# A change to a kernel

A Trainium2 kernel in raw Bass. Each change is traced through the code before it is run; then its result is given, and at the end why.

## The inputs

From the reference program:

~~~python
kernel_name = 'mk_adj_preln_d1_adj_r2_1c3452'
~~~

The reference program's inputs, by name, type and shape:

~~~text
x: float32 [2048, 256]
adj: int32 [2048, 2048]
nodemask: int32 [2048]
L0_gnn_h_target: float32 [2048, 256]
L0_gnn_ln1_scale: float32 [256]
L0_gnn_ln1_bias: float32 [256]
L0_gnn_Wq: float32 [256, 256]
L0_gnn_bq: float32 [256]
L0_gnn_Wk: float32 [256, 256]
L0_gnn_bk: float32 [256]
L0_gnn_Wv: float32 [256, 256]
L0_gnn_bv: float32 [256]
L0_gnn_Wo: float32 [256, 256]
L0_gnn_bo: float32 [256]
L0_gnn_ln2_scale: float32 [256]
L0_gnn_ln2_bias: float32 [256]
L0_gnn_W1: float32 [256, 1024]
L0_gnn_W2: float32 [1024, 256]
~~~

## The kernel

This version passes the check below. Parts that the changes do not touch are left out, as marked.

~~~python
from contextlib import ExitStack
import concourse.bass as bass
from concourse import mybir
F32 = mybir.dt.float32
F32R = mybir.dt.float32r
BF16 = mybir.dt.bfloat16
I32 = mybir.dt.int32
ACT = mybir.ActivationFunctionType
ALU = mybir.AluOpType
AX_X = mybir.AxisListType.X
P = 128
HEADS = 8
HD = 32
EPS = 1e-5
SAFE = 60.0
# ... lines 16 to 22 stand in the diff
def graph_attention(nc, x, adj, nodemask, h_target, ln1_scale, ln1_bias, Wq, bq, Wk, bk, Wv, bv, Wo, bo,
                    ln2_scale, ln2_bias, W1, W2, out):
    S, D = x.shape
    FF = W1.shape[1]
    NCH = S // CHUNK
    ST = S // P
    DC = D // P
    FC = FF // P
    GROUPS = D // P
    PER = P // HD
    PAIRS = PER // 2
    UG = ST * PAIRS
    UNITS = GROUPS * UG
    AUX = 3 * HD
    KROWS = AUX + 2
    QSCALE = float(HD) ** -0.5
    STACKS = 16 * 3 * PER
# ... lines 40 to 45 stand in the diff
    def add_index(g, i, pair):
        return g * OPS + max(ADDED.index(i) - 1, 0) * PAIRS + pair
    x_rows = x.rearrange("(n p) d -> p n d", p=P)
    ht_rows = h_target.rearrange("(n p) d -> p n d", p=P)
    out_rows = out.rearrange("(n p) d -> p n d", p=P)
    adj_rows = adj.rearrange("(n p) s -> n p s", p=P)
    ht_saved = nc.dram_tensor("ht_saved", [S, D], F32).ap()
    hts_rows = ht_saved.rearrange("(n p) d -> p n d", p=P)
    ctx_saved = nc.dram_tensor("ctx_saved", [D, S], F32).ap()
    sums_saved = nc.dram_tensor("sums_saved", [HEADS, S], F32).ap()
    inverse_saved = nc.dram_tensor("inverse_saved", [HEADS, S], F32).ap()
    with ExitStack() as ctx:
        def sb(name, shape, dt, scope=ctx):
            return scope.enter_context(nc.sbuf_tensor(name, shape, dt))
        def sem(name):
            return ctx.enter_context(nc.semaphore(name))
        slot = [ctx.enter_context(nc.psum_tensor(f"slot{i}", [P, 2, CHUNK], F32)) for i in range(SLOTS)]
        acc = ctx.enter_context(nc.psum_tensor("acc", [P, 2, CHUNK], F32))
        side = ctx.enter_context(nc.psum_tensor("side", [P, 2, CHUNK], F32))
# ... lines 65 to 73 stand in the diff
        kbias = sb("kbias", [P, GROUPS], F32)
        qbias = sb("qbias", [P, GROUPS], F32)
        vmean = sb("vmean", [P, GROUPS], F32)
# ... lines 77 to 81 left out
        kmax = sb("kmax", [P, GROUPS], F32)
        nmax = sb("nmax", [P, GROUPS], F32)
        bound = sb("bound", [P, 1], F32)
# ... lines 85 to 92 stand in the diff
        early = att.enter_context(ExitStack())
        xs = sb("xs", [P, ST, D], F32, early)
        sb("even_halves", [P, 2, ST, CHUNK], BF16, early)
        w_raw = sb("w_raw", [P, 3, DC, D], F32, early)
        wk_hi = sb("wk_hi", [P, DC, D], F32R, early)
        wk_lo = sb("wk_lo", [P, DC, D], F32R, early)
# ... lines 99 to 104 left out
        qst = sb("qst", [P, 2, HEADS, CHUNK], F32R, att)
        maskT = sb("maskT", [P, 2, ST, CHUNK], BF16, att)
        rows = sb("rows", [P, TILES, D], F32, att)
        with ExitStack() as parts:
            late_hi = sb("late_hi", [P, DC, CHUNK], F32R, parts)
            late_lo = sb("late_lo", [P, DC, CHUNK], F32R, parts)
# ... lines 111 to 117 stand in the diff
            proj_odd = sb("proj_odd", [P, GROUPS, CHUNK], F32, early2)
            proj_hi_odd = sb("proj_hi_odd", [P, GROUPS, CHUNK], F32, early2)
            rT_hi = sb("rT_hi", [P, DC, CHUNK], F32R, early2)
            rT_lo = sb("rT_lo", [P, DC, CHUNK], F32R, early2)
            rows_first = sb("rows_first", [P, TILES, D], F32, early2)
            node_row = sb("node_row", [P, S], BF16, early2)
# ... lines 124 to 126 left out
            shift_s = sb("shift_s", [P, ST, 1], F32, early2)
        probs = sb("probs", [P, RING, 2, CHUNK], F32, att)
        psum2 = sb("added", [P, PAIRS, 2, CHUNK], F32, att)
# ... lines 130 to 141 stand in the diff
        g_lo = sb("g_lo", [P, FC, CHUNK], F32R, ffn)
        dT = sb("dT", [P, DC, CHUNK], F32, ffn)
        cT = sb("cT", [P, DC, CHUNK], F32, ffn)
        cT_hi = sb("cT_hi", [P, DC, CHUNK], F32R, ffn)
        cT_lo = sb("cT_lo", [P, DC, CHUNK], F32R, ffn)
        mean_part = sb("mean_part", [P, DC, CHUNK], F32, ffn)
# ... lines 148 to 166 left out
        w1_lo = sb("w1_lo", [P, DC, FF], F32R, ffn)
        w2_hi = sb("w2_hi", [P, FC, D], F32R, ffn)
        w2_lo = sb("w2_lo", [P, FC, D], F32R, ffn)
        sb("odd_mask", [P, ST, CHUNK], BF16, ffn)
        w1_raw = sb("w1_raw", [P, DC, FF], F32, ffn)
        w2_raw = w1_raw[:].rearrange("p c n -> p (c n)").rearrange("p (f d) -> p f d", f=FC)
# ... lines 173 to 178 stand in the diff
        pool_made = sem("pool_made")
        keys_oned = sem("keys_oned")
# ... lines 181 to 194 left out
        k_projected = sem("k_projected")
# ... lines 196 to 199 left out
        k_stacked = sem("k_stacked")
# ... lines 201 to 203 left out
        k_norm_max = sem("k_norm_max")
# ... lines 205 to 211 left out
        projected = sem("projected")
# ... lines 213 to 216 left out
        stacked = sem("stacked")
        q_zeroed = sem("q_zeroed")
# ... lines 219 to 227 left out
        q_copied = sem("q_copied")
        max_adj_in = sem("max_adj_in")
        max_tested = sem("max_tested")
        max_scored = sem("max_scored")
        max_masked = sem("max_masked")
        max_taken = sem("max_taken")
        max_col = sem("max_col")
        max_turned = sem("max_turned")
        max_split = sem("max_split")
        max_stacked = sem("max_stacked")
        scored = sem("scored")
        masked = sem("masked")
        exped = sem("exped")
        used = sem("used")
        added = sem("added")
        context_done = sem("context_done")
        closed = sem("closed")
        evacuated = sem("evacuated")
        saved = sem("saved")
# ... lines 247 to 275 left out
        gate = {n: sem(f"gate_{n}") for n in ("sp", "pool", "dve", "pe")}
# ... lines 277 to 317 left out
        def cols(c):
            return bass.ds(c * CHUNK, CHUNK)
# ... lines 320 to 330 left out
        KBUF = [(proj, proj_hi), (proj_odd, proj_hi_odd)]
        qst_flat = qst[:].rearrange("p b h t -> p (b h) t")
        mask_flat = maskT[:].rearrange("p b i t -> p (b i) t")
        def qpart(c):
            return (1 - c % 2) * HEADS
        @block.sync
        def _(sp):
            def after(semaphore, value):
                sp.wait_ge(semaphore, value)
                sp.sem_inc(gate["sp"], 1)
            def turn_mask(c, t, par):
                after(adj_in, 16 * (c * TILES + t + 1))
                if isinstance(c, int) and c == 0:
                    dst = mask_flat[:, 0:ST, t * P:(t + 1) * P]
                else:
                    dst = mask_flat[:, bass.ds(par * ST, ST), t * P:(t + 1) * P]
                sp.dma_start_transpose(dst, adj_raw[:]).then_inc(mask_turned, 16)
            def keep_rows(src, c):
                after(norm_t, (c + 1) * LN_STEPS)
                sp.dma_start(hts_rows[:, of_chunk(c), :], src[:]).then_inc(ht_kept, 16)
            def stack_queries(c):
                after(split_lo, c + 1)
                base = HEADS if isinstance(c, int) else sp.snap(qpart(c))
                for j in range(PER):
                    for part in range(3):
# ... lines 356 to 358 left out
                        sp.dma_start(qst_flat[HD * part:HD * part + HD, heads, :].bitcast(F32),
                                     src[HD * j:HD * j + HD, :, :]).then_inc(stacked, 16)
                heads = slice(base, base + HEADS) if isinstance(c, int) else bass.ds(base, HEADS)
                dst = qst_flat[AUX:KROWS, heads, :].bitcast(F32).rearrange("r h t -> r (h t)")
                sp.dma_start(dst.rearrange("r (k z) -> r k z", z=ZROW),
                             zeros[:, None, :].to_broadcast([2, HEADS * CHUNK // ZROW, ZROW])
                             ).then_inc(q_zeroed, 16)
            def load_flag():
                return sp.value_load(flag[0:1, 0:1], min_val=0, max_val=1)
            def find_maximum(c, general):
# ... lines 369 to 380 stand in the diff
                    for t in range(TILES):
                        for part in range(2):
                            sp.dma_start(
                                qst_flat[AUX + part:AUX + part + 1, bass.ds(qpart(c), HEADS),
                                         t * P:(t + 1) * P].bitcast(F32),
                                mrow[t * HEADS:(t + 1) * HEADS, part, :].bitcast(F32)).then_inc(max_stacked, 16)
                with sp.Else():
                    sp.sem_inc(q_copied, 16 * (HEADS // 2))
# ... lines 389 to 397 stand in the diff
                sp.wait_ge(inverted, INV * (part + 1))
                sp.dma_start(packed(inverse_saved, part), sums[:, places(part)]).then_inc(inverses_out, 16)
# ... lines 400 to 412 left out
            for c in range(NCH):
                turn_mask(0, c, 0)
                sp.wait_ge(k_split_lo, c + 1)
                whole, hi = KBUF[c % 2]
                for j in range(PER):
                    for part in range(3):
                        src = whole if part == 1 else hi
                        sp.dma_start(kst[HD * part:HD * part + HD, j::PER, c * CHUNK:(c + 1) * CHUNK].bitcast(F32),
                                     src[HD * j:HD * j + HD, :, :]).then_inc(k_stacked, 16)
            keep_rows(rows_first, 0)
            stack_queries(0)
            sp.sem_inc(saved, 32)
            sp.wait_ge(flag_ready, 2)
            general = load_flag()
            sp.sem_inc(flag_read, 1)
            find_maximum(0, general)
            def front(c):
                after(norms, c)
                after(max_turned, c)
                sp.dma_start(rows[:], ht_rows[:, of_chunk(c), :]).then_inc(rows_in, 16)
# ... lines 433 to 452 stand in the diff
            sp.wait_ge(norms, NCH)
            sp.wait_ge(ht_kept, 16 * NCH)
            sp.wait_ge(mask_turned, 16 * TILES * NCH)
            sp.wait_ge(scored, c * UNITS + 1)
            sp.wait_ge(masked, c * UNITS + SLOTS + 1)
            sp.dma_start(wo_raw[:], Wo.rearrange("(c p) n -> p c n", p=P)).then_inc(w3_in, 16)
            sp.dma_start(w1_raw[:], W1.rearrange("(c p) n -> p c n", p=P)).then_inc(w3_in, 16)
            sp.wait_ge(saved, 32 * (c * GROUPS + 1))
# ... lines 461 to 497 left out
        def _(pool):
            def after(semaphore, value):
                pool.wait_ge(semaphore, value)
                pool.sem_inc(gate["pool"], 1)
            def load_adj(c, t, first=False):
                if not first:
                    after(mask_turned, 16 * (c * TILES + t))
                pool.dma_start(adj_raw[:], adj_rows[bass.ds(c * TILES + t, 1)].rearrange("o p s -> (o p) s")
                               ).then_inc(adj_in, 16)
# ... lines 507 to 523 left out
            for c in range(NCH):
# ... lines 525 to 531 left out
                if c:
                    whole, hi = KBUF[(c - 1) % 2]
# ... lines 534 to 538 left out
            whole, hi = KBUF[(NCH - 1) % 2]
            pool.wait_ge(k_split_hi, NCH)
            nc.gpsimd.tensor_tensor(whole[:].bitcast(F32R), whole[:], hi[:], ALU.subtract).then_inc(k_split_lo, 1)
            def turned_lo(c, hi, lo):
                pool.wait_ge(hi_ready, c + 1)
                nc.gpsimd.tensor_tensor(lo, turned_full, hi.bitcast(F32), ALU.subtract).then_inc(lo_ready, 1)
            def queries_lo(c):
                pool.wait_ge(squared, c + 1)
                pool.wait_ge(split_hi, c + 1)
                nc.gpsimd.tensor_tensor(proj[:].bitcast(F32R), proj[:], proj_hi[:], ALU.subtract
# ... lines 549 to 562 stand in the diff
            pool.wait_ge(flag_ready, 2)
            general = pool.value_load(flag[0:1, 0:1], min_val=0, max_val=1)
            pool.sem_inc(flag_read, 1)
            after(mask_turned, 16 * TILES)
            find_maximum(0, general)
            def add_up(c, g, i, pair):
# ... lines 569 to 571 left out
                pool.wait_ge(exped, c * UNITS + (g * ST + i) * PAIRS + pair + 1)
                if i == ADDED[1]:
                    after(closed, c * GROUPS + g + 1)
                    nc.gpsimd.tensor_tensor(psum2[:, pair], at(ADDED[0]), at(i), ALU.add).then_inc(added, 1)
                else:
                    after(added, k - PAIRS + 1 + 1)
                    nc.gpsimd.tensor_tensor(psum2[:, pair], psum2[:, pair], at(i), ALU.add).then_inc(added, 1)
# ... lines 579 to 586 stand in the diff
                    for i in ADDED[1:]:
                        for pair in range(PAIRS):
                            add_up(c, g, i, pair)
                        if (g, i) in todo:
                            todo[g, i]()
            def weight_lo(k):
                dst, src, hi = ((wo_lo, wo_raw[:], wo_hi), (w1_lo, w1_raw[:], w1_hi), (w2_lo, w2_raw, w2_hi))[k]
                pool.wait_ge(w3_hi, k + 1)
                nc.gpsimd.tensor_tensor(dst[:], src, hi[:].bitcast(F32), ALU.subtract).then_inc(w3_lo, 1)
            pool.sem_inc(added, 1)
            with pool.Fori(0, NCH - 1) as c:
                chunk(c, False)
                after(flag_ready, 2 * (c + 1) + 2)
                general = pool.value_load(flag[0:1, 0:1], min_val=0, max_val=1)
# ... lines 601 to 640 left out
        def _(act):
# ... lines 642 to 654 left out
            def source_out(c):
                whole, hi = KBUF[c % 2]
# ... lines 657 to 667 left out
            for c in range(NCH):
# ... lines 669 to 677 left out
                nc.scalar.copy(rT_hi[:], turned_full).then_inc(k_hi, 1)
            source_out(NCH - 1)
            def queries_affine(c, hi, first=False):
                act.wait_ge(turned, c + 1)
                if first:
                    act.wait_ge(k_lo, NCH)
                    act.wait_ge(v_projected, NCH)
                else:
                    act.wait_ge(ht_kept, 16 * (c + 1))
                    act.wait_ge(stacked, STACKS * c)
                    act.wait_ge(max_stacked, 16 * 2 * TILES * c)
                affine(side, affine_out)
# ... lines 690 to 696 stand in the diff
                    nc.scalar.activation(proj[:, g, :], side[:, g, :], ACT.Identity, bias=qbias[:, g:g + 1],
                                         scale=QSCALE).then_inc(proj_out, 1)
            def queries_split(c):
                act.wait_ge(proj_out, GROUPS * (c + 1))
                act.wait_ge(lo_ready, c + 1)
                nc.scalar.activation(squares_late, proj[:], ACT.Square).then_inc(squared, 1)
                nc.scalar.copy(proj_hi[:].bitcast(F32R), proj[:]).then_inc(split_hi, 1)
            queries_affine(0, rT_hi[:], first=True)
            queries_out(0, first=True)
            queries_split(0)
            act.wait_ge(vmean_done, 1)
            nc.scalar.mul(vmean[:], acc[:, 0, 0:GROUPS], 1.0 / S).then_inc(vmean_ready, 1)
            act.wait_ge(vmean_ready, 1)
            act.sem_inc(evacuated, 2)
# ... lines 711 to 718 stand in the diff
                nc.scalar.copy(dst[:], src).then_inc(w3_hi, 1)
# ... lines 720 to 739 stand in the diff
            def context_hi(c):
                act.wait_ge(divided, 4 * (c + 1))
                nc.scalar.copy(cT_hi[:], cT[:]).then_inc(c_hi, 1)
            def turned_y(c):
                act.wait_ge(y_turned, c + 1)
                nc.scalar.copy(yT_hi[:], side[:]).then_inc(y_hi, 1)
# ... lines 746 to 760 left out
                gelu(c)
                turned_y(c + 1)
# ... lines 763 to 771 stand in the diff
                layer_stats(dve, xs[:, ts], stats_s[:, ts], moments_s[:, 0, ts], rstd_s[:, 0, ts], HALF, norm_a,
                            half * per)
                nc.vector.scalar_tensor_tensor(out=shift_s[:, ts], in0=moments_s[:, 0, ts, 0:1], scalar=-1.0,
                                               in1=rstd_s[:, 0, ts], op0=ALU.mult, op1=ALU.mult).then_inc(norm_a, 1)
            def second_norm(half):
                ts = slice(half * HALF, (half + 1) * HALF)
                per = stat_steps(HALF) + HALF
                dve.wait_ge(rectified, HALF * (half + 1))
# ... lines 780 to 803 left out
            def test_mask(c, t):
                dve.wait_ge(mask_turned, 16 * (c * TILES + t + 1))
                if isinstance(c, int) and c == 0:
                    m = mask_flat[:, 0:ST, t * P:(t + 1) * P]
                else:
                    m = mask_flat[:, bass.ds((c % 2) * ST, ST), t * P:(t + 1) * P]
                nc.vector.tensor_scalar(m, m, 0.0, None, ALU.is_equal).then_inc(mask_tested, 1)
# ... lines 811 to 821 left out
            def target_bound(c):
                dve.wait_ge(norms, c + 1)
                nc.vector.tensor_reduce(nmax[:], side[:], AX_X, ALU.max).then_inc(norm_max, 1)
                dve.wait_ge(norm_max, 2 * c + 1)
                nc.vector.tensor_tensor(nmax[:], nmax[:], kmax[:], ALU.mult).then_inc(norm_max, 1)
                dve.wait_ge(norm_max, 2 * c + 2)
                nc.vector.tensor_reduce(bound[:], nmax[:], AX_X, ALU.max).then_inc(bound_col, 1)
            def decide(c, first=False):
                dve.wait_ge(bound_row, c + 1)
                nc.vector.tensor_reduce(bound1[:], side[0:1, 0, 0:P], AX_X, ALU.max).then_inc(flag_ready, 1)
                dve.wait_ge(flag_ready, 2 * c + 1)
                if not first:
                    dve.wait_ge(flag_read, 4 * c)
                nc.vector.tensor_scalar(flag[:], bound1[:], SAFE * SAFE, None, ALU.is_gt).then_inc(flag_ready, 1)
            def load_flag(c):
                dve.wait_ge(flag_ready, 2 * c + 2)
                dve.sem_inc(gate["dve"], 1)
                general = dve.value_load(flag[0:1, 0:1], min_val=0, max_val=1)
                dve.sem_inc(flag_read, 1)
                return general
# ... lines 842 to 872 stand in the diff
                    dve.wait_ge(max_col, 2 * c + 2)
                    nc.vector.tensor_copy(mrow[:, 0, :], mneg).then_inc(max_split, 1)
                    dve.wait_ge(max_split, 2 * c + 1)
# ... lines 876 to 882 stand in the diff
                    dve.sem_inc(max_split, 2)
            target_bound(0)
            decide(0, first=True)
            dve.sem_inc(masked, SLOTS)
            general = load_flag(0)
            find_maximum(0, general)
            def invert(part):
# ... lines 890 to 892 left out
                nc.vector.tensor_scalar(no_edge[:, at], sums[:, at], 0.0, None, ALU.is_equal).then_inc(inverted, 1)
                dve.wait_ge(inverted, base + 1)
                nc.vector.tensor_tensor(sums[:, at], sums[:, at], no_edge[:, at], ALU.add).then_inc(inverted, 1)
                dve.wait_ge(inverted, base + 2)
                nc.vector.reciprocal(sums[:, at], sums[:, at]).then_inc(inverted, 1)
                dve.wait_ge(inverted, base + 3)
                nc.vector.scalar_tensor_tensor(out=sums[:, at], in0=no_edge[:, at], scalar=1.0, in1=sums[:, at],
                                               op0=ALU.is_lt, op1=ALU.mult).then_inc(inverted, 1)
            def ring_free(c, u):
                if u >= RING:
                    return c * UNITS + u - RING + 1
                before = u + (UNITS - 1 - u) // RING * RING
                return c * UNITS + before + 1 - UNITS
            def chunk(c, last):
                n = c + 1
                flagged = []
# ... lines 909 to 916 stand in the diff
                        todo[u]()
                    i = u % UG // PAIRS
                    if u == 0:
                        dve.wait_ge(mask_tested, TILES * (c + 1))
                    dve.wait_ge(scored, c * UNITS + u + 1)
                    dve.wait_ge(used, ring_free(c, u) + RING)
                    k = [add_index(g, j, pr) + 1 for g in range(GROUPS) for j in ADDED for pr in range(PAIRS)
                         if (g * ST + j) * PAIRS + pr <= u - RING]
                    dve.wait_ge(added, c * ADDS + (k[-1] if k else 0) + 1)
# ... lines 926 to 987 left out
        def _(pe):
            def turn(dst, src, t0, signal):
                for t in range(TILES):
# ... lines 991 to 998 stand in the diff
                                   hi[:, d, :], lo[:, d, :], d == 0, d == DC - 1)
                mm.then_inc(signal, 1)
            def take_norms(squares, signal):
                for g in range(GROUPS):
                    mm = pe.matmul(side[:, g, :], headsum[:], squares[:, g, :], start=True, stop=True)
                mm.then_inc(signal, 1)
            def turn_source(c):
                half = c * TILES // HALF
                pe.wait_ge(norm_b, half * (stat_steps(HALF) + HALF) + stat_steps(HALF)
# ... lines 1008 to 1011 left out
            pe.wait_ge(pool_made, 4 + PER)
            turn_source(0)
            pe.wait_ge(w_lo_ready, 3)
            for c in range(NCH):
                if c + 1 < NCH:
                    turn_source(c + 1)
# ... lines 1018 to 1024 stand in the diff
                    for d in range(DC):
                        ts = slice(t * P, (t + 1) * P)
                        mm = three(pe.matmul, acc4[:, t, :], rT_hi[:, d, ts], rT_lo[:, d, ts],
                                   wv_hi[:, d, :], wv_lo[:, d, :], d == 0, d == DC - 1)
# ... lines 1029 to 1051 stand in the diff
                for i in range(ST):
                    mm = pe.matmul(acc[:, 0, g:g + 1], V[:, i, g * P:(g + 1) * P], ones[:, 0:1],
                                   start=(i == 0), stop=(i == ST - 1))
            mm.then_inc(vmean_done, 1)
            bound_to_row(0)
            pe.sem_inc(used, RING)
            pe.sem_inc(closed, 1)
            def load_flag(c):
                pe.wait_ge(flag_ready, 2 * c + 2)
                pe.sem_inc(gate["pe"], 1)
                general = pe.value_load(flag[0:1, 0:1], min_val=0, max_val=1)
                pe.sem_inc(flag_read, 1)
# ... lines 1064 to 1083 stand in the diff
                    pe.sem_inc(max_scored, TILES * HEADS * 2)
                    pe.sem_inc(max_turned, 1)
            general = load_flag(0)
            find_maximum(0, general)
            def scores(c, u):
                g, i, pair = u // UG, u % UG // PAIRS, u % PAIRS
                pe.wait_ge(masked, c * UNITS + u + 1)
                for k in range(2):
                    h = g * PER + 2 * pair + k
                    mm = pe.matmul(slot[u % SLOTS][:, k, :], kst[0:KROWS, h, i * P:(i + 1) * P],
                                   qst_flat[0:KROWS, bass.ds(qpart(c) + h, 1), :].rearrange("p o t -> p (o t)"),
                                   start=True, stop=True)
                mm.then_inc(scored, 1)
            def context(c, g, i):
# ... lines 1098 to 1101 left out
                for j in range(PER):
                    h = g * PER + j
                    mm = pe.matmul(acc[HD * j:HD * j + HD, 0, :], V[:, i, h * HD:(h + 1) * HD],
# ... lines 1105 to 1109 left out
            def add_sums(c, g, i):
                u = (g * ST + i) * PAIRS
                first = i == TAKEN[0]
                if first:
                    pe.wait_ge(evacuated, 2 * (c * GROUPS + g) + 2)
                for j in range(PER):
                    mm = pe.matmul(acc[HD * j:HD * j + HD, 1, :], ones[:], probs[:, (u + j // 2) % RING, j % 2, :],
                                   start=first, stop=False)
                mm.then_inc(used, PAIRS)
            def close(c, g):
                pe.wait_ge(added, c * ADDS + (g + 1) * OPS + 1)
                for j in range(PER):
# ... lines 1122 to 1156 stand in the diff
                pe.wait_ge(c_lo, c + 1)
                for t in range(TILES):
                    ts = slice(t * P, (t + 1) * P)
                    for d in range(DC):
                        mm = three(pe.matmul, side4[:, t, :], cT_hi[:, d, ts], cT_lo[:, d, ts],
                                   wo_hi[:, d, :], wo_lo[:, d, :], d == 0, d == DC - 1)
                mm.then_inc(attended, 1)
# ... lines 1164 to 1166 left out
            def widen(c, first=False):
                pe.wait_ge(y_lo, c + 1)
                for f in range(FC):
# ... lines 1170 to 1172 left out
                    for d in range(DC):
                        mm = three(pe.matmul, slot[f % 2][:, f // 2 % 2, :], w1_hi[:, d, fs], w1_lo[:, d, fs],
                                   yT_hi[:, d, :], yT_lo[:, d, :], d == 0, d == DC - 1)
                    mm.then_inc(ff1, 1)
            def narrow(c, first=False):
# ... lines 1178 to 1180 left out
                for t in range(TILES):
                    ts = slice(t * P, (t + 1) * P)
                    for f in range(FC):
                        mm = three(pe.matmul, acc4[:, t, :], g_hi[:, f, ts], g_lo[:, f, ts],
# ... lines 1185 to 1218 left out
~~~

## The check

Each version is built for the chip and then run in the instruction-level simulator with its race detector on. The run must end, and the outputs must be finite and agree with the reference within bounds. A version can fail by a data race, a semaphore race, a deadlock, NaN or inf, wrong values, a read of memory that it has not written, or a refusal by the build. The simulator fills memory that was never written with NaN and refuses most reads of bytes that still belong to an earlier tile.

## Change 1, to the kernel above

~~~diff
--- before.py
+++ after.py
@@ -16,7 +16,7 @@
 MASKED = -(2.0 ** 100)
 CHUNK = 512
 TILES = CHUNK // P
-RING = 7
+RING = 8
 SLOTS = 2
 RSQRT_GUESS = 0x5F3759DF
 NEWTON = 3
@@ -40,6 +40,7 @@
     HALF = ST // 2
     ZROW = 64
     ADDED = [0, 1, 3, 6, 8, 11, 13]
+    AHEAD = SLOTS + 2
     TAKEN = [i for i in range(ST) if i not in ADDED]
     OPS = (len(ADDED) - 1) * PAIRS
     ADDS = GROUPS * OPS
@@ -65,9 +66,9 @@
         side4 = side[:].rearrange("p a (b c) -> p (a b) c", c=D)
         acc4 = acc[:].rearrange("p a (b c) -> p (a b) c", c=D)
         ident = sb("ident", [P, P], F32)
+        zeros = ident[0:2, P - ZROW:P]
         ones = sb("ones", [P, HD], F32)
         headsum = sb("headsum", [P, P], BF16)
-        zeros = sb("zeros", [2, ZROW], F32)
         gamma1 = sb("gamma1", [P, DC], F32)
         beta1 = sb("beta1", [P, DC], F32)
         nodes = sb("nodes", [P, ST], F32)
@@ -85,8 +86,7 @@
         bound1 = sb("bound1", [1, 1], F32)
         flag = sb("flag", [1, 1], I32)
         mcol = sb("mcol", [P, TILES * HEADS], F32)
-        sums = sb("sums", [P, HEADS * S // P], F32)
-        no_edge = sb("no_edge", [P, HEADS * S // P], F32)
+        mpart = sb("mpart", [P, TILES * HEADS, 2], F32)
         att = ctx.enter_context(ExitStack())
         kst = sb("kst", [P, HEADS, S], F32R, att)
         V = sb("V", [P, ST, D], F32, att)
@@ -111,7 +111,7 @@
         proj = sb("proj", [P, GROUPS, CHUNK], F32, att)
         proj_hi = sb("proj_hi", [P, GROUPS, CHUNK], F32, att)
         adj_raw = sb("adj_raw", [P, S], BF16, att)
-        evac = sb("evac", [P, 2, CHUNK], F32, att)
+        evac = sb("evac", [P, CHUNK], F32, att)
         wq_hi = sb("wq_hi", [P, DC, D], F32R, att)
         wq_lo = sb("wq_lo", [P, DC, D], F32R, att)
         with ExitStack() as early2:
@@ -130,12 +130,10 @@
         turned_full = rows[:].rearrange("p t d -> p (t d)").rearrange("p (d t) -> p d t", d=DC)
         squares_late = turned_full.bitcast(BF16).rearrange("p d t -> p (d t)")[:, 0:GROUPS * CHUNK].rearrange(
             "p (g t) -> p g t", g=GROUPS)
-        squares_early = evac[:].bitcast(BF16).rearrange("p d t -> p (d t)")[:, 0:GROUPS * CHUNK].rearrange(
-            "p (g t) -> p g t", g=GROUPS)
+        squares_early = evac[:].bitcast(BF16).rearrange("p (g t) -> p g t", g=GROUPS)
         mneg = proj[0:TILES * HEADS, 0, 0:P]
         mrow = proj[0:TILES * HEADS, 1, 0:2 * P].bitcast(F32R).rearrange("p (a t) -> p a t", a=2)
-        mpart = evac[:, 0, 0:2 * TILES * HEADS].rearrange("p (a b) -> p a b", b=2)
-        qcopy = [probs[:, k] for k in range(HEADS // 2)]
+        qcopy = [turned_full, proj_hi[:]]
         att.close()
         ffn = ctx.enter_context(ExitStack())
         g_hi = sb("g_hi", [P, FC, CHUNK], F32R, ffn)
@@ -173,6 +171,8 @@
         wo_raw = sb("wo_raw", [P, DC, D], F32, ffn)
         wo_hi = sb("wo_hi", [P, DC, D], F32R, ffn)
         wo_lo = sb("wo_lo", [P, DC, D], F32R, ffn)
+        sums = sb("sums", [P, HEADS * S // P], F32, ffn)
+        no_edge = sb("no_edge", [P, HEADS * S // P], F32, ffn)
         params_in = sem("params_in")
         nodes_in = sem("nodes_in")
         consts = sem("consts")
@@ -369,12 +369,11 @@
                 with sp.If(general):
                     after(stacked, STACKS * (c + 1))
                     after(norms, c + 1)
-                    after(used, c * UNITS + RING)
-                    after(added, c * ADDS + 1)
-                    if isinstance(c, int):
-                        sp.wait_ge(k_stacked, STACKS * NCH)
                     for k in range(HEADS // 2):
-                        sp.dma_start(qcopy[k][0:AUX], qst_flat[0:AUX, bass.ds(qpart(c) + 2 * k, 2), :].bitcast(F32)
+                        if k > 1:
+                            after(max_masked, (c * HEADS // 2 + k - 1) * TILES * PAIRS * 2)
+                        sp.dma_start(qcopy[k % 2][0:AUX],
+                                     qst_flat[0:AUX, bass.ds(qpart(c) + 2 * k, 2), :].bitcast(F32)
                                      ).then_inc(q_copied, 16)
                     after(max_split, 2 * c + 2)
                     after(q_zeroed, 16 * (c + 1))
@@ -389,9 +388,10 @@
                     sp.sem_inc(max_stacked, 16 * 2 * TILES)
             def save_context(c, g):
                 G = c * GROUPS + g
+                after(evacuated, 2 * (G + 1) + 1)
+                sp.dma_start(ctx_saved[g * P:(g + 1) * P, cols(c)], evac[:]).then_inc(saved, 16)
                 after(evacuated, 2 * (G + 1) + 2)
-                sp.dma_start(ctx_saved[g * P:(g + 1) * P, cols(c)], evac[:, 0, :]).then_inc(saved, 16)
-                sp.dma_start(sums_saved[g * PER:(g + 1) * PER, cols(c)], evac[0:P:HD, 1, :]).then_inc(saved, 16)
+                sp.dma_start(sums_saved[g * PER:(g + 1) * PER, cols(c)], evac[0:P:HD, :]).then_inc(saved, 16)
             def load_sums(part):
                 sp.dma_start(sums[:, places(part)], packed(sums_saved, part)).then_inc(sums_in, 16)
             def store_inverses(part):
@@ -433,20 +433,20 @@
                 after(mask_tested, 4 * c)
                 after(masked, (c - 1) * UNITS + SLOTS + 1)
                 turn_mask(c, 0, c % 2)
+                keep_rows(rows, c)
                 turn_mask(c, 1, c % 2)
-                keep_rows(rows, c)
                 turn_mask(c, 2, c % 2)
                 after(scored, (c - 1) * UNITS + 1)
                 stack_queries(c)
             with sp.Fori(0, NCH - 1) as c:
                 front(c + 1)
+                turn_mask(c + 1, 3, (c + 1) % 2)
                 save_context(c, 0)
-                turn_mask(c + 1, 3, (c + 1) % 2)
                 after(flag_ready, 2 * (c + 1) + 2)
                 general = load_flag()
                 sp.sem_inc(flag_read, 1)
+                find_maximum(c + 1, general)
                 save_context(c, 1)
-                find_maximum(c + 1, general)
             c = NCH - 1
             sp.wait_ge(stacked, STACKS * NCH)
             sp.wait_ge(max_stacked, 16 * 2 * TILES * NCH)
@@ -549,14 +549,15 @@
                                         ).then_inc(split_lo, 1)
             def find_maximum(c, general):
                 with pool.If(general):
-                    for t in range(TILES):
-                        if t:
-                            after(max_taken, (c * TILES + t) * 2 * HEADS)
-                        pool.dma_start(adj_raw[:], adj_rows[bass.ds(c * TILES + t, 1)].rearrange(
-                            "o p s -> (o p) s")).then_inc(max_adj_in, 16)
-                    after(max_taken, (c + 1) * TILES * 2 * HEADS)
+                    for k in range(HEADS // 2):
+                        for t in range(TILES):
+                            if k or t:
+                                after(max_masked, ((c * HEADS // 2 + k) * TILES + t) * 2 * 2)
+                            pool.dma_start(adj_raw[:], adj_rows[bass.ds(c * TILES + t, 1)].rearrange(
+                                "o p s -> (o p) s")).then_inc(max_adj_in, 16)
+                    after(max_masked, (c + 1) * TILES * 2 * HEADS)
                 with pool.Else():
-                    pool.sem_inc(max_adj_in, 16 * TILES)
+                    pool.sem_inc(max_adj_in, 16 * TILES * HEADS // 2)
             pool.wait_ge(v_projected, NCH)
             turned_lo(0, rT_hi[:], rT_lo[:])
             queries_lo(0)
@@ -579,8 +580,8 @@
             def chunk(c, last):
                 todo = {
                     (0, 1): lambda: load_adj(c + 1, 0), (0, 6): lambda: load_adj(c + 1, 1),
-                    (0, 11): lambda: load_adj(c + 1, 2), (0, 13): lambda: turned_lo(c + 1, late_hi[:], late_lo[:]),
-                    (1, 6): lambda: queries_lo(c + 1), (1, 8): lambda: load_adj(c + 1, 3)}
+                    (0, 8): lambda: turned_lo(c + 1, late_hi[:], late_lo[:]), (0, 11): lambda: load_adj(c + 1, 2),
+                    (0, 13): lambda: queries_lo(c + 1), (1, 3): lambda: load_adj(c + 1, 3)}
                 if last:
                     todo = {(0, 6): lambda: weight_lo(0), (0, 11): lambda: weight_lo(1), (1, 11): lambda: weight_lo(2)}
                 for g in range(GROUPS):
@@ -690,7 +691,7 @@
                 act.wait_ge(affine_out, DC * (c + 1))
                 nc.scalar.copy(hi, turned_full).then_inc(hi_ready, 1)
             def queries_out(c, first=False):
-                act.wait_ge(projected, c + 1)
+                act.wait_ge(projected, GROUPS * (c + 1))
                 if first:
                     act.wait_ge(k_stacked, STACKS * NCH)
                 for g in range(GROUPS):
@@ -711,8 +712,12 @@
             def evacuate(c, g, b):
                 G = c * GROUPS + g
                 act.wait_ge(closed if b else context_done, G + 2 if b else G + 1)
-                act.wait_ge(saved, 32 * G + 32)
-                nc.scalar.copy(evac[:, b, :], acc[:, b, :]).then_inc(evacuated, 1)
+                act.wait_ge(saved, 16 * (2 * G + b) + 32)
+                nc.scalar.copy(evac[:], acc[:, b, :]).then_inc(evacuated, 1)
+            def exponentials(c, u):
+                act.wait_ge(masked, c * UNITS + u + 1 + SLOTS)
+                r = probs[:, u % RING]
+                nc.scalar.activation(r, r, ACT.Exp).then_inc(exped, 1)
             def weight_hi(k):
                 dst, src = ((wo_hi, wo_raw[:]), (w1_hi, w1_raw[:]), (w2_hi, w2_raw))[k]
                 act.wait_ge(w3_in, 32 if k < 2 else 48)
@@ -720,20 +725,22 @@
             def chunk(c, last):
                 n = c + 1
                 todo = {
-                    24: lambda: queries_affine(n, late_hi[:]), 36: lambda: queries_out(n), 38: lambda: queries_split(n)}
+                    15: lambda: queries_affine(n, late_hi[:]), 27: lambda: queries_out(n), 29: lambda: queries_split(n)}
                 if last:
                     todo = {10: lambda: weight_hi(0), 16: lambda: weight_hi(1), 50: lambda: weight_hi(2)}
-                for g in range(GROUPS - 1):
-                    todo[(g + 1) * UG + 2] = lambda: evacuate(c, g, 0)
-                    todo[(g + 1) * UG + 5] = lambda: evacuate(c, g, 1)
-                for u in range(UNITS):
+                for g in range(GROUPS):
+                    todo[(g + 1) * UG + 2] = lambda g=g: evacuate(c, g, 0)
+                    todo[(g + 1) * UG + 4] = lambda g=g: evacuate(c, g, 1)
+                for u in range(AHEAD, UNITS + AHEAD):
                     if u in todo:
                         todo[u]()
-                    act.wait_ge(masked, c * UNITS + u + 1 + SLOTS)
-                    r = probs[:, u % RING]
-                    nc.scalar.activation(r, r, ACT.Exp).then_inc(exped, 1)
-                evacuate(c, GROUPS - 1, 0)
+                    if u < UNITS:
+                        exponentials(c, u)
+                    elif not last:
+                        exponentials(n, u - UNITS)
                 evacuate(c, GROUPS - 1, 1)
+            for u in range(AHEAD):
+                exponentials(0, u)
             with act.Fori(0, NCH - 1) as c:
                 chunk(c, False)
             chunk(NCH - 1, True)
@@ -763,9 +770,8 @@
             gelu(NCH - 1)
         @block.vector
         def _(dve):
-            nc.vector.memset(zeros[:], 0.0).then_inc(k_norm_max, 1)
             nc.vector.memset(kmax[:], 0.0).then_inc(k_norm_max, 1)
-            MADE = 2
+            MADE = 1
             def first_norm(half):
                 ts = slice(half * HALF, (half + 1) * HALF)
                 per = stat_steps(HALF) + 1
@@ -842,31 +848,31 @@
             def find_maximum(c, general):
                 with dve.If(general):
                     dve.wait_ge(stacked, STACKS * (c + 1))
-                    dve.wait_ge(saved, 32 * (c * GROUPS + 1))
-                    k = 0
-                    for t in range(TILES):
-                        dve.wait_ge(max_adj_in, 16 * (c * TILES + t + 1))
-                        nc.vector.tensor_scalar(adj_raw[:], adj_raw[:], 0.0, None, ALU.is_equal
-                                                ).then_inc(max_tested, 1)
-                        dve.wait_ge(max_tested, c * TILES + t + 1)
-                        for h in range(HEADS):
-                            for half in range(2):
-                                step = c * TILES * HEADS * 2 + k
-                                dve.wait_ge(max_scored, step + 1)
-                                if k:
-                                    dve.wait_ge(max_taken, step)
-                                nc.vector.scalar_tensor_tensor(
-                                    out=proj[:].rearrange("p a t -> p (a t)"),
-                                    in0=adj_raw[:, half * 2 * CHUNK:(half + 1) * 2 * CHUNK], scalar=MASKED,
-                                    in1=side[:].rearrange("p a t -> p (a t)"), op0=ALU.mult,
-                                    op1=ALU.add).then_inc(max_masked, 1)
-                                dve.wait_ge(max_masked, step + 1)
-                                nc.vector.tensor_reduce(mpart[:, t * HEADS + h, half:half + 1],
-                                                        proj[:].rearrange("p a t -> p (a t)"), AX_X, ALU.max
-                                                        ).then_inc(max_taken, 1)
-                                k += 1
+                    n = 0
+                    for k in range(HEADS // 2):
+                        for t in range(TILES):
+                            dve.wait_ge(max_adj_in, 16 * ((c * HEADS // 2 + k) * TILES + t + 1))
+                            nc.vector.tensor_scalar(adj_raw[:], adj_raw[:], 0.0, None, ALU.is_equal
+                                                    ).then_inc(max_tested, 1)
+                            dve.wait_ge(max_tested, (c * HEADS // 2 + k) * TILES + t + 1)
+                            for h in (2 * k, 2 * k + 1):
+                                for half in range(2):
+                                    step = c * TILES * HEADS * 2 + n
+                                    dve.wait_ge(max_scored, step + 1)
+                                    if n:
+                                        dve.wait_ge(max_taken, step)
+                                    nc.vector.scalar_tensor_tensor(
+                                        out=proj[:].rearrange("p a t -> p (a t)"),
+                                        in0=adj_raw[:, half * 2 * CHUNK:(half + 1) * 2 * CHUNK], scalar=MASKED,
+                                        in1=side[:].rearrange("p a t -> p (a t)"), op0=ALU.mult,
+                                        op1=ALU.add).then_inc(max_masked, 1)
+                                    dve.wait_ge(max_masked, step + 1)
+                                    nc.vector.tensor_reduce(mpart[:, t * HEADS + h, half:half + 1],
+                                                            proj[:].rearrange("p a t -> p (a t)"), AX_X, ALU.max
+                                                            ).then_inc(max_taken, 1)
+                                    n += 1
                     dve.wait_ge(max_taken, (c + 1) * TILES * HEADS * 2)
-                    nc.vector.tensor_reduce(mcol[:], mpart, AX_X, ALU.max).then_inc(max_col, 1)
+                    nc.vector.tensor_reduce(mcol[:], mpart[:], AX_X, ALU.max).then_inc(max_col, 1)
                     dve.wait_ge(max_turned, c + 1)
                     nc.vector.tensor_scalar(mneg, side[0:TILES * HEADS, 0, 0:P], -1.0, None, ALU.mult
                                             ).then_inc(max_col, 1)
@@ -876,7 +882,7 @@
                     nc.vector.tensor_tensor(mrow[:, 1, :], mneg, mrow[:, 0, :].bitcast(F32), ALU.subtract
                                             ).then_inc(max_split, 1)
                 with dve.Else():
-                    dve.sem_inc(max_tested, TILES)
+                    dve.sem_inc(max_tested, TILES * HEADS // 2)
                     dve.sem_inc(max_masked, TILES * HEADS * 2)
                     dve.sem_inc(max_taken, TILES * HEADS * 2)
                     dve.sem_inc(max_col, 2)
@@ -909,8 +915,8 @@
                 todo = {20: lambda: invert(0)} if last else {
                     6: lambda: target_norm(rows, n),
                     8: lambda: layer_apply(rows, moments, rstd, TILES, norm_t),
-                    14: lambda: test_mask(n, 0), 28: lambda: test_mask(n, 1), 41: lambda: target_bound(n),
-                    44: lambda: test_mask(n, 2), 46: lambda: decide(n), 56: lambda: test_mask(n, 3),
+                    16: lambda: test_mask(n, 0), 24: lambda: test_mask(n, 1), 36: lambda: target_bound(n),
+                    40: lambda: test_mask(n, 2), 42: lambda: decide(n), 54: lambda: test_mask(n, 3),
                     60: lambda: flagged.append(load_flag(n))}
                 for u in range(UNITS):
                     if u in todo:
@@ -991,8 +997,8 @@
                     for d in range(DC):
                         mm = pe.transpose(dst[:, d, t * P:(t + 1) * P], src[:, t0 + t, d * P:(d + 1) * P], ident[:])
                 mm.then_inc(signal, 1)
-            def project(dst, w_hi, w_lo, hi, lo, signal):
-                for g in range(GROUPS):
+            def project(dst, w_hi, w_lo, hi, lo, signal, groups):
+                for g in groups:
                     for d in range(DC):
                         out_cols = slice(g * P, (g + 1) * P)
                         mm = three(pe.matmul, dst[:, g, :], w_hi[:, d, out_cols], w_lo[:, d, out_cols],
@@ -1018,7 +1024,7 @@
                 pe.wait_ge(k_lo, c + 1)
                 if c:
                     pe.wait_ge(k_out, GROUPS * c)
-                project(slot[1], wk_hi, wk_lo, rT_hi, rT_lo, k_projected)
+                project(slot[1], wk_hi, wk_lo, rT_hi, rT_lo, k_projected, range(GROUPS))
                 if c:
                     pe.wait_ge(v_ready, c)
                 for t in range(TILES):
@@ -1029,23 +1035,24 @@
                 mm.then_inc(v_projected, 1)
                 pe.wait_ge(k_squared, c + 1)
                 if c:
-                    pe.wait_ge(k_norm_max, 4 + 2 * c - 1)
+                    pe.wait_ge(k_norm_max, 3 + 2 * c - 1)
                 take_norms(squares_early, k_norms)
             def turn_target(c, src):
                 pe.wait_ge(norm_t, (c + 1) * LN_STEPS)
                 turn(side, src, 0, turned)
-            def project_target(c, hi, lo):
+            def project_target(c, hi, lo, g):
                 pe.wait_ge(lo_ready, c + 1)
-                project(side, wq_hi, wq_lo, hi, lo, projected)
+                project(side, wq_hi, wq_lo, hi, lo, projected, [g])
             def target_norms(c):
                 pe.wait_ge(squared, c + 1)
                 take_norms(squares_late, norms)
             def bound_to_row(c):
                 pe.wait_ge(bound_col, c + 1)
                 pe.transpose(side[0:1, 0, 0:P], bound[:], ident[:]).then_inc(bound_row, 1)
-            pe.wait_ge(k_norm_max, 4 + 2 * NCH - 1)
+            pe.wait_ge(k_norm_max, 3 + 2 * NCH - 1)
             turn_target(0, rows_first)
-            project_target(0, rT_hi, rT_lo)
+            for g in range(GROUPS):
+                project_target(0, rT_hi, rT_lo, g)
             target_norms(0)
             pe.wait_ge(v_ready, NCH)
             for g in range(GROUPS):
@@ -1064,20 +1071,21 @@
                 return general
             def find_maximum(c, general):
                 with pe.If(general):
-                    pe.wait_ge(q_copied, 16 * (HEADS // 2) * (c + 1))
-                    k = 0
-                    for t in range(TILES):
-                        for h in range(HEADS):
-                            for half in range(2):
-                                step = c * TILES * HEADS * 2 + k
-                                if k:
-                                    pe.wait_ge(max_masked, step)
-                                for b in range(2):
-                                    s0 = (2 * half + b) * CHUNK
-                                    mm = pe.matmul(side[:, b, :], qcopy[h // 2][0:AUX, h % 2, t * P:(t + 1) * P],
-                                                   kst[0:AUX, h, s0:s0 + CHUNK].bitcast(F32), start=True, stop=True)
-                                mm.then_inc(max_scored, 1)
-                                k += 1
+                    n = 0
+                    for k in range(HEADS // 2):
+                        pe.wait_ge(q_copied, 16 * (HEADS // 2 * c + k + 1))
+                        for t in range(TILES):
+                            for h in range(2):
+                                for half in range(2):
+                                    if n:
+                                        pe.wait_ge(max_masked, c * TILES * HEADS * 2 + n)
+                                    for b in range(2):
+                                        s0 = (2 * half + b) * CHUNK
+                                        mm = pe.matmul(side[:, b, :], qcopy[k % 2][0:AUX, h, t * P:(t + 1) * P],
+                                                       kst[0:AUX, 2 * k + h, s0:s0 + CHUNK].bitcast(F32),
+                                                       start=True, stop=True)
+                                    mm.then_inc(max_scored, 1)
+                                    n += 1
                     pe.wait_ge(max_col, 2 * c + 1)
                     pe.transpose(side[0:TILES * HEADS, 0, 0:P], mcol[:], ident[:]).then_inc(max_turned, 1)
                 with pe.Else():
@@ -1122,35 +1130,39 @@
                     mm = pe.matmul(acc[HD * j:HD * j + HD, 1, :], ones[:], psum2[:, j // 2, j % 2, :],
                                    start=False, stop=True)
                 mm.then_inc(closed, 1)
+            def queries_ready(c):
+                pe.wait_ge(stacked, STACKS * (c + 1))
+                pe.wait_ge(q_zeroed, 16 * (c + 1))
+                pe.wait_ge(max_stacked, 16 * 2 * TILES * (c + 1))
             def chunk(c, last):
                 n = c + 1
                 todo = {} if last else {
-                    20: lambda: turn_target(n, rows), 30: lambda: project_target(n, late_hi, late_lo),
-                    40: lambda: target_norms(n), 44: lambda: bound_to_row(n)}
-                pe.wait_ge(stacked, STACKS * (c + 1))
-                pe.wait_ge(q_zeroed, 16 * (c + 1))
-                pe.wait_ge(max_stacked, 16 * 2 * TILES * (c + 1))
-                for u in range(-SLOTS, UNITS + 2):
+                    12: lambda: turn_target(n, rows), 22: lambda: project_target(n, late_hi, late_lo, 0),
+                    24: lambda: project_target(n, late_hi, late_lo, 1), 34: lambda: target_norms(n),
+                    38: lambda: bound_to_row(n), 60: lambda: find_maximum(n, load_flag(n)),
+                    61: lambda: queries_ready(n)}
+                for u in range(UNITS):
                     if u in todo:
                         todo[u]()
-                    if u + SLOTS < UNITS:
-                        scores(c, u + SLOTS)
-                    k = u // PAIRS - 1
-                    if k < 0:
-                        continue
+                    if u + AHEAD < UNITS:
+                        scores(c, u + AHEAD)
+                    elif not last:
+                        scores(n, u + AHEAD - UNITS)
+                    k = u // PAIRS
                     if u % PAIRS == 0:
                         context(c, k // ST, k % ST)
                     elif k % ST not in ADDED:
                         add_sums(c, k // ST, k % ST)
-                    if u > UG and u % UG == 2:
-                        close(c, u // UG - 1)
+                    if u == UG:
+                        close(c, 0)
                 close(c, GROUPS - 1)
             pe.wait_ge(keys_oned, 1)
             pe.wait_ge(k_stacked, STACKS * NCH)
+            queries_ready(0)
+            for u in range(AHEAD):
+                scores(0, u)
             with pe.Fori(0, NCH - 1) as c:
                 chunk(c, False)
-                general = load_flag(c + 1)
-                find_maximum(c + 1, general)
             chunk(NCH - 1, True)
             pe.wait_ge(w3_lo, 3)
             def attend(c):
~~~

### Trace

**Step 1. Diff in order.**
- RING 7→8 and AHEAD = 4 are set. `zeros` becomes a view of `ident`.
- `sums` and `no_edge` move to the ffn scope. `mpart` gets its own buffer. `evac` halves to [P, CHUNK].
- `qcopy` moves from four `probs` slots to `turned_full` (`rows`) and `proj_hi`.
- SP: `find_maximum` reuses two copies, `save_context` saves one bank at a time, and keep_rows, turn_mask 3 and save_context are reordered.
- Pool: `max_adj_in` counts 16 loads per chunk, and todo places shift.
- ACT: `projected` counts groups, `evacuate` uses one buffer, and exponentials run AHEAD.
- DVE: the zeros memset goes, `find_maximum` loops by head pair, and todo places shift.
- PE: `project` runs by group, `find_maximum` goes by pair at u=60, `queries_ready` sits at 61, and scores run AHEAD across chunks.

**Step 2. Constants.** The code implies S=2048, D=256: ST=16, NCH=4, TILES=4, GROUPS=2, PER=4, PAIRS=2, UG=32, UNITS=64, STACKS=192, ADDS=24. With ADDED up to 13, ST=16 fits.

**Step 3. Space and zeros.** `probs` gains 4096 B and `evac` gives back 2048. `zeros` gives back 256, `sums` plus `no_edge` 1024, and `mpart` takes 256. Net is +1024 B per partition while attention lives; the total cannot be formed from the printed lines. `ident[0:2, 64:128]` lies off the diagonal of rows 0 and 1, so it holds zeros. Its first DMA follows `split_lo`, which descends from PE transposes behind `pool_made`. `MADE` 2→1 matches `4 + 2 * c - 1` becoming `3 + ...`.

**Step 4. qcopy.** Could `rows` or `proj_hi` still be in use? SP waits `stacked` and `norms` for this chunk, so the stack DMAs from `proj_hi` and the read of `squares_late` are over. Copy k=2 waits `max_masked` ≥ (4c+1)·16, which is every step of pair 0, so PE has read copy 0. The next write to `rows` in `front` waits `max_turned`. The removed `k_stacked` wait is still implied: queries_out(0) waits it before `proj_out`, which leads through `split_lo` and `stacked` to `q_copied`. Closed by that chain.

**Step 5. find_maximum counts.** Pool: 4·4 loads of 16 make 256, and Else adds 16·4·8//2 = 256. Reload (k,t) waits ((4c+k)·4+t)·4 masked steps, so the previous tile's four reads of `adj_raw` are done. `max_tested` is 16 in both arms and `max_masked` 64. The counts agree.

**Step 6. projected.** Chunk 0 calls `project_target` twice, and `queries_out` waits GROUPS·(c+1) = 2. This matters because `proj` is allocated after `parts` closes and so lies over `late_hi`; both groups have finished when ACT overwrites it.

**Step 7. The single evac buffer, c=0.** `saved` starts at 32 and `evacuated` at 2. evacuate(0,0,0) waits `saved` ≥ 32 and raises `evacuated` to 3. evacuate(0,0,1) waits `saved` ≥ 16·1+32 = 48, so it needs the DMA of the context half. That is `sp.dma_start(ctx_saved[...], evac[:])` in save_context(0, 0), its only possible source. Formerly the two halves had separate space, and both waited only for the previous group's save.

**Step 8. Who holds SP before that save?** In the Fori body SP runs `front(c + 1)`, then `turn_mask(c + 1, 3, ...)`, then `save_context(c, 0)`. The turn waits `adj_in` ≥ 16·(4+3+1) = 128. Four loads for chunk 0 and tiles 0, 1 and 2 of chunk 1 give 112. The last 16 come from Pool's load_adj(1, 3), now at place (1, 3).

**Step 9. When does Pool reach (1, 3)?** `for i in ADDED[1:]` does i=1, then i=3, and the todo follows both `add_up` calls of i=3. These wait `exped` ≥ (16+3)·2+pair+1 = 39 and 40, so units 38 and 39 must be exponentiated. For i=1 the waits are 35 and 36, plus `closed` ≥ 2, which PE gives at u=32.

**Step 10. Can ACT give exped 39?** ACT's todo puts `evacuate(c, g, 1)` at (0+1)·32+4 = 36, before exponentials(0, 36). After the four prelude units and loop trips 4 to 35, `exped` is 36. Trip 36 stops at `saved` ≥ 48. So:
- ACT at trip 36 needs SP's save_context(0, 0);
- SP stands in turn_mask(1, 3), before that save, and needs Pool's load_adj(1, 3);
- Pool stands in add_up(0, 1, 3, 0) at `exped` ≥ 39 and needs ACT past trip 36.

The cycle is closed. Does another increment help? `saved` is raised in the printed lines only by SP's initial 32 and the two saves, and `exped` only by `exponentials`. `add_up` has left-out lines, but its printed wait on `exped` suffices. Each engine takes its own stream in order, so no timing avoids this.

**Step 11. Is trip 36 reached?** ACT 15 needs PE's turn at 12; PE 22 needs Pool at (0,8), that is `exped` 18; ACT 27 needs PE 24; Pool (0,13) needs ACT 29 and `exped` 28. PE has issued scores four units ahead each time, and DVE's ring needs only unit u−8. PE at u=32 waits at most on evacuate(0,0,0) at ACT 34, which needs masks PE can feed. Nothing printed blocks earlier.

**Step 12. Chunk boundary on PE.** At u=60, todo runs `find_maximum`, and the same trip then calls scores(n, 0), because 60+4 is not below 64. `queries_ready(n)` comes only at 61. scores(n, 0) waits only `masked`, so its read of `qst` rows 0 to 97 is not ordered against the maximum-row DMAs of chunk n. When the flag is set, PE's arm does not wait `max_stacked`. This is a data race in its own right when the flag is set, but it sits at trip 60 of chunk 0, past the stall at 36.

**Step 13. Weighing.** Two faults stand. The three-engine wait in chunk 0 is certain on every schedule and is met before PE's trip 60; the unguarded scores(n, 0) would be a race if the run got there with the flag set. The `//` on a loop register in `c * HEADS // 2` is a small unknown of the builder. The forecast is a deadlock in the first loop trip: ACT on `saved`, SP on `adj_in`, Pool on `exped`.

Verdict before the run: it deadlocks (chance of passing: 3 in 100).

### Result

The version deadlocked.

~~~text
DeadlockException: Deadlock detected!
simulate(): machine quiescent with 22 timeline(s) still parked — deadlock:
  Core 0: ACT waits for SP, SP waits for PL, PL waits for ACT.
  The program has branches, so an instruction said to be still to come may never run.
  Core 0: ACT is stuck at I-1678 (TensorCopy, kernel.py:716): saved (Sem170) is 32 and must be >= 48. SP I-401 (DMACopy, kernel.py:392) would add 16, but comes 6 instructions after I-379, where SP is stuck; 7 more instructions would add to it.
  Core 0: SP is stuck at I-379 (EventSemaphore, just before kernel.py:347): adj_in (Sem149) is 112 and must be >= 128. PL I-818 (DMACopy, kernel.py:505) adds 16 on each pass of its loop, and PL is stuck in that loop at I-948; 3 more instructions would add to it.
  Core 0: PL is stuck at I-948 (RegisterAlu, just before kernel.py:579): exped (Sem164) is 36 and must be >= 39. ACT I-1503 (Activation, kernel.py:720) adds 1 on each pass of its loop, and ACT is stuck in that loop at I-1678; 123 m
~~~

## Trying a fix

Step 10 found this cycle: ACT's evacuate wants `saved` 48 (has 32), SP's turn_mask wants `adj_in` 128 (112), Pool's add_up wants `exped` 39 (36). Saving before turn_mask cuts it. Step 12's late queries_ready is mended too.

~~~diff
--- before.py
+++ after.py
@@ -371,4 +371,6 @@
                     after(norms, c + 1)
                     for k in range(HEADS // 2):
+                        if k:
+                            after(q_copied, 16 * (c * HEADS // 2 + k))
                         if k > 1:
                             after(max_masked, (c * HEADS // 2 + k - 1) * TILES * PAIRS * 2)
@@ -441,6 +443,6 @@
             with sp.Fori(0, NCH - 1) as c:
                 front(c + 1)
+                save_context(c, 0)
                 turn_mask(c + 1, 3, (c + 1) % 2)
-                save_context(c, 0)
                 after(flag_ready, 2 * (c + 1) + 2)
                 general = load_flag()
@@ -1140,6 +1142,6 @@
                     12: lambda: turn_target(n, rows), 22: lambda: project_target(n, late_hi, late_lo, 0),
                     24: lambda: project_target(n, late_hi, late_lo, 1), 34: lambda: target_norms(n),
-                    38: lambda: bound_to_row(n), 60: lambda: find_maximum(n, load_flag(n)),
-                    61: lambda: queries_ready(n)}
+                    38: lambda: bound_to_row(n),
+                    60: lambda: (find_maximum(n, load_flag(n)), queries_ready(n))}
                 for u in range(UNITS):
                     if u in todo:
~~~

Both halves now leave evac without waiting for Pool's load at (1, 3), so ACT passes trip 36. At trip 60 the queries are complete before scores(n, 0). Each query copy also waits for the one before, since copies in flight together could mix their `q_copied` counts. No count or space changes. The left-out code of the last chunk and the moved `sums` remain the main risk; a pass is likelier than not. Chance of passing: 74 in 100.

The patched version passed the check.

The run confirms that the three-engine wait is gone; it was not run on a chip. The patch cures it by restoring the old order of save and turn, and so gives up turning tile 3 ahead of the save. The `queries_ready` and `q_copied` hunks were not tested alone, so the run proves neither hazard. They give up a trip of slack at 61 and the overlap of query copies.

## Why change 1 failed

The deciding rule is that each engine takes its own waits in order; it follows from the code and the message. The original kernel also put the save first, and with two banks in `evac` neither group-0 evacuation needed a new save. Either of these kept the cycle open. These are the program's own semaphores, so a chip would hang too (not run).

The trace in hindsight. The forecast of a deadlock was right, by the right cause. Steps 7 to 10 decided it.

Step 11 is false in "PE at u=32 waits at most on evacuate(0,0,0)": `close(c, 0)` in that trip also waits `added` ≥ 12+1 = 13. Pool supplies it by i=13 of group 0, so the conclusion holds. The waits of `context` are left out.

Step 12's race was never reached in the failing version, and the patched version moves `queries_ready(n)` ahead of `scores(n, 0)`, so no run printed here tests it. Step 12 does not mention that `masked` leads back through DVE's `test_mask(n, 3)` to an SP transpose issued after the stack DMAs. The Trainium skill ("DMA: Bandwidth & Descriptors") says that DMA completion is not FIFO per issuing engine, but also that an SDMA engine's increment lands only after every earlier write from that engine, so that the transpose's full count covers the stack DMAs on the engines they share. For the stack and zero DMAs, "This is a data race in its own right" is therefore not shown. That path does not cover the maximum-row DMAs. With the flag set, SP starts them only after `max_split`, which follows PE's own `max_turned`, and in change 1 PE waits for `max_stacked` only at trip 61. For them step 12 holds by the code.

Step 4 does not consider that query copies 0 and 1 can be in flight together on `q_copied` when the flag is set. PE's wait for `16 * (HEADS // 2 * c + k + 1)` is meant to count copy `k`, but the increments of copy `k + 1` can fill it, since they are ordered neither after the wait nor after those of copy `k`. The patched version orders them, but no run shows that they raced.

To carry over. When a double buffer is cut to one and its refill gains a wait on a store, follow that store's queue: check that no wait placed before it there depends, through other engines, on something the refilling engine does only after the refill.
